# A change to a kernel

A Trainium2 kernel in raw Bass. Each change is traced through the code before it is run; then its result is given, and at the end why.

## The inputs

From the reference program:

~~~python
kernel_name = 'mk_macaron_d1_jaxref_r8_4f4652'
~~~

The reference program's inputs, by name, type and shape:

~~~text
L0_attn_x: float32 [4, 256, 256]
L0_attn_Wr: float32 [256, 256]
L0_attn_Wk: float32 [256, 256]
L0_attn_Wv: float32 [256, 256]
L0_attn_Wg: float32 [256, 256]
L0_attn_Wo: float32 [256, 256]
L0_attn_time_decay: float32 [16, 16]
L0_attn_time_first: float32 [16, 16]
L0_attn_tm_k: float32 [256]
L0_attn_tm_v: float32 [256]
L0_attn_tm_r: float32 [256]
L0_attn_tm_g: float32 [256]
L0_attn_ln_w: float32 [256]
L0_attn_ln_b: float32 [256]
L0_ffn_gate_weight: float32 [16, 256]
L0_ffn_e_score_correction_bias: float32 [16]
L0_ffn_gate_proj: float32 [16, 176, 256]
L0_ffn_up_proj: float32 [16, 176, 256]
L0_ffn_down_proj: float32 [16, 256, 176]
L0_ffn_shared_gate_w: float32 [352, 256]
L0_ffn_shared_up_w: float32 [352, 256]
L0_ffn_shared_down_w: float32 [256, 352]
~~~

## The kernel

This version passes the check below. Parts that the changes do not touch are left out, as marked.

~~~python
from contextlib import ExitStack
import concourse.bass as bass
import numpy as np
from concourse import mybir
F32 = mybir.dt.float32
F32R = mybir.dt.float32r
ALU = mybir.AluOpType
ACT = mybir.ActivationFunctionType
AX_X = mybir.AxisListType.X
P = 128
BATCH, SEQ, C = 4, 256, 256
TOKENS = BATCH * SEQ
HALVES = 2
N = TOKENS // HALVES
HB = BATCH // HALVES
K = C // P
HEADS, D = 16, 16
E, I, GROUPS, TOP_GROUPS, TOP_K, N_SHARED = 16, 176, 4, 2, 6, 2
ROUTE_SCALE = 2.5
EPS = 1e-5
SHARED_TILES = -(-I * N_SHARED // P)
EXPERT_TILES = E * I // P
TILES = SHARED_TILES + EXPERT_TILES
PASSES = 2 * HALVES
STEPS = PASSES * TILES
WCOLS = 2 * K * P + C
TT = N // P
UNITS = K * D
RAW, GR, DR = 3, 3, 5
BR, IR = 2, 3
CR = 3
PR, VR, SR = 3, 4, 3
DOWN_LAG = 2
GU = 2 * K * P
C_HEAD, C_IDENT, C_GATE = 0, P, 2 * P
C_BIAS = C_GATE + K * E
C_RSTE = C_BIAS + E
C_RSTG = C_RSTE + TT * E
C_PAR = C_RSTG + TT * GROUPS
PARAMS = ("time_decay", "time_first", "tm_v", "tm_k", "tm_r", "tm_g", "ln_w", "ln_b")
C_END = C_PAR + K * len(PARAMS)
MIX = ("v", "k", "r", "g")
AT_SPLIT, AT_NORM_B, AT_DECAY = 5, 10, 14
AT_NORM_A, AT_MIX, AT_UNITS, AT_PREP = 2, 3, 6, 7
SLOTS_PER_STEP, SCAN_LAG, READ_LAG, SUM_LAG = 3, 1, 2, 4
SLOTS = UNITS + SUM_LAG
V_AHEAD, CB_AHEAD = 4, 3
AT_OUT = AT_UNITS + -(-SLOTS // SLOTS_PER_STEP)
AT_HALF_OUT = AT_UNITS + (D - 1 + SUM_LAG) // SLOTS_PER_STEP + 1
AT_NORM_O, AT_NORM_F = AT_OUT + 1, AT_OUT + 3
assert AT_NORM_F + 3 < TILES
EARLY, MIDDLE, LATE = range(3)
def norm_places():
    places = {"f1": ((AT_NORM_B, LATE), (AT_NORM_B + 1, MIDDLE))}
    for a in range(HALVES):
        at = TILES * (a + 1)
        places[f"a{a}"] = ((at + AT_NORM_A, EARLY), (at + AT_NORM_A, LATE))
        places[f"o{a}"] = ((at + AT_NORM_O, MIDDLE), (at + AT_NORM_O + 1, EARLY))
        places[f"f{a + 2}"] = ((at + AT_NORM_F, LATE), (at + AT_NORM_F + 1, MIDDLE))
    return places
PLACES = norm_places()
ROUTE_AT = (-1, AT_NORM_B + 2, TILES + AT_NORM_F + 2, 2 * TILES + AT_NORM_F + 2)
def means_at(s, *where):
    return [n for n in PLACES if PLACES[n][0][0] == s and PLACES[n][0][1] in where]
def variances_at(s, *where):
    return [n for n in PLACES if PLACES[n][1][0] == s and PLACES[n][1][1] in where]
def routed_at(s):
    return ROUTE_AT.index(s) if s in ROUTE_AT else None
NORM = {"f0": 0, "f1": 1, "a0": 2, "o0": 3, "f2": 4, "a1": 5, "o1": 6, "f3": 7}
def macaron(nc, x_d, w_d, aw_d, c_d, sums_d, comb_d, out_d):
    ctx = ExitStack()
    with ctx:
        def sb(name, shape, dt=F32):
            return ctx.enter_context(nc.sbuf_tensor(name, shape, dt))
        def pb(name, shape):
            return ctx.enter_context(nc.psum_tensor(name, shape, F32))
        def sem(name):
            return ctx.enter_context(nc.semaphore(name))
        cst = sb("cst", [P, C_END])
        ones_c = sb("ones_c", [P, P])
        sum_j = sb("sum_j", [P, D, P])
        head_ones = cst[:, C_HEAD:C_HEAD + P]
        ident = cst[:, C_IDENT:C_IDENT + P]
        gate_t = cst[:, C_GATE:C_GATE + K * E].rearrange("p (k e) -> p k e", k=K)
        bias = cst[:, C_BIAS:C_BIAS + E]
        def par(name, k):
            at = C_PAR + K * PARAMS.index(name) + k
            return cst[:, at:at + 1]
        eps = sb("eps", [P, 1])
        lam = sb("lam", [P, K])
# ... lines 91 to 98 left out
        w_raw = sb("w_raw", [P, RAW, WCOLS])
        w_hi = sb("w_hi", [P, GR, GU], F32R)
        w_lo = sb("w_lo", [P, GR, GU], F32R)
        d_hi = sb("d_hi", [P, DR, C], F32R)
        d_lo = sb("d_lo", [P, DR, C], F32R)
        h_hi = sb("h_hi", [P, 2, K, N], F32R)
        h_lo = sb("h_lo", [P, 2, K, N], F32R)
        sil = sb("sil", [P, BR, N])
        inter = sb("inter", [P, BR, N])
        in_hi = sb("in_hi", [P, IR, N], F32R)
        in_lo = sb("in_lo", [P, IR, N], F32R)
        cb = sb("cb", [P, CR, N])
        var_t = sb("var_t", [P, N // 32, 32])
        sd = sb("sd", [P, N // 32])
        rsd = sb("rsd", [P, N // 32])
        rstd = sb("rstd", [P, N])
        score = sb("score", [P, TT, E])
        choice = sb("choice", [P, TT, E])
        pair = sb("pair", [P, 2, TT * GROUPS, 2])
        g4 = sb("g4", [P, 8, TT, GROUPS])
        g1 = sb("g1", [P, 8, TT])
        rt = sb("rt", [P, 5, TT, E])
        top8 = sb("top8", [P, TT, 8])
        comb = sb("comb", [P, TT, E])
        comb_t = sb("comb_t", [E, N])
        ha = sb("ha", [P, K, N])
        hf = ha
        xx = sb("xx", [P, K, N])
        xm = sb("xm", [P, 2, K, N])
        xc, sq = xm[:, 0], xm[:, 1]
        xm_hi = sb("xm_hi", [P, 2, K, N], F32R)
        xm_lo = sb("xm_lo", [P, 2, K, N], F32R)
        proj = {m: sb(f"{m}_t", [P, K, N]) for m in MIX}
        vb = sb("vb", [P, VR, N])
        kv = early[:, 0:2 * N].rearrange("p (r t) -> p r t", r=2)
        state = sb("state", [P, SR, N + 1])
        rs = early[:, 2 * N:].rearrange("p (r t) -> p r t", r=PR)
        og, og_hi, og_lo = xm[:, 1], xm_hi[:, 1], xm_lo[:, 1]
        ysb = xm[:, 0]
        Y = pb("Y", [P, K, N])
        G = pb("G", [P, N])
        U = pb("U", [P, N])
        O = pb("O", [P, N])
        A = [pb("A0", [P, N]), pb("A1", [P, N])]
        c_loaded, aw_loaded = sem("c_loaded"), sem("aw_loaded")
        cb_loaded = [sem(f"cb_loaded{i}") for i in range(CR)]
        comb_stored = sem("comb_stored")
        sum_loaded = sem("sum_loaded")
        x_loaded = [sem(f"x_loaded{half}") for half in range(HALVES)]
        w_loaded = [sem(f"w_loaded{i}") for i in range(RAW)]
        ones_set, eps_set, lam_done, decay_done, dt_set, dt_done = (
            sem(n) for n in ("ones_set", "eps_set", "lam_done", "decay_done", "dt_set", "dt_done"))
        state0_set = sem("state0_set")
        aw_hi_done, aw_lo_done = sem("aw_hi_done"), sem("aw_lo_done")
        ln_sum, ln_mean, ln_xc, ln_sq, ln_sqsum, ln_var, ln_turned, ln_sd, ln_rsd, ln_rstd, ln_h = (
            sem(n) for n in ("ln_sum", "ln_mean", "ln_xc", "ln_sq", "ln_sqsum", "ln_var", "ln_turned",
                             "ln_sd", "ln_rsd", "ln_rstd", "ln_h"))
        h_hi_done, h_lo_done = sem("h_hi_done"), sem("h_lo_done")
        w_hi_done, w_lo_done, d_hi_done, d_lo_done = (
            sem(n) for n in ("w_hi_done", "w_lo_done", "d_hi_done", "d_lo_done"))
        g_done, u_done, down_done = sem("g_done"), sem("u_done"), sem("down_done")
        sil_done, up_done, scaled_done = sem("sil_done"), sem("up_done"), sem("scaled_done")
        in_hi_done, in_lo_done, ffn_added = sem("in_hi_done"), sem("in_lo_done"), sem("ffn_added")
        logits_done, tanh_done, route_step, comb_done, comb_tr, comb_t_done = (
            sem(n) for n in ("logits_done", "tanh_done", "route_step", "comb_done", "comb_tr", "comb_t_done"))
        xx_done, xm_done, xm_hi_done, xm_lo_done, proj_mm, proj_out = (
            sem(n) for n in ("xx_done", "xm_done", "xm_hi_done", "xm_lo_done", "proj_mm", "proj_out"))
        gate_sig, ruk_done, r_masked, diag_mm, diag_v = (
            sem(n) for n in ("gate_sig", "ruk_done", "r_masked", "diag_mm", "diag_v"))
        vb_loaded = [sem(f"vb_loaded{i}") for i in range(VR)]
        kv_done, scan_done, rs_done, red_done, o_added, o_gated = (
            sem(n) for n in ("kv_done", "scan_done", "rs_done", "red_done", "o_added", "o_gated"))
        og_hi_done, og_lo_done, wo_mm, y_out, z_step, att_added = (
            sem(n) for n in ("og_hi_done", "og_lo_done", "wo_mm", "y_out", "z_step", "att_added"))
        out_stored = sem("out_stored")
        block = ctx.enter_context(nc.Block())
        def half_x(half):
            return x[:, :, half * N:(half + 1) * N]
        cb_count = {x: ((x % TILES - SHARED_TILES + 1) * P - 1) // I - (x % TILES - SHARED_TILES) * P // I + 1
                    for x in range(STEPS) if x % TILES >= SHARED_TILES}
        def cb_value(s):
            slot = experts_before(s) % CR
            return 16 * sum(c for x, c in cb_count.items() if x <= s and experts_before(x) % CR == slot)
        def over_k(ap):
            return ap.unsqueeze(1).broadcast_to([P, K, N])
        def experts_before(s):
            return s // TILES * EXPERT_TILES + max(0, s % TILES - SHARED_TILES)
        def is_expert(s):
            return s % TILES >= SHARED_TILES
        def slots_of(p, t):
            if p not in (1, 2) or not AT_UNITS <= t < AT_OUT:
                return ()
            first = (t - AT_UNITS) * SLOTS_PER_STEP
            return tuple(n for n in range(first, first + SLOTS_PER_STEP) if n < SLOTS)
        @block.sync
        def _(sp):
            sp.dma_start(half_x(0), x_d[:, :, 0:N]).then_inc(x_loaded[0], 16)
            def load_vb(a, n):
                i = UNITS * a + n
                if n >= UNITS:
                    return
                k, j = divmod(n, D)
                if i >= VR:
                    sp.wait_ge(kv_done, i - VR + 1)
                rows = proj["v"][j::D, k, :]
                sp.dma_start(vb[:, i % VR, :], rows.unsqueeze(1).broadcast_to([P // D, D, N])).then_inc(
                    vb_loaded[i % VR], 16)
            def pieces(s):
                first = (s % TILES - SHARED_TILES) * P
                at = first
                while at < first + P:
                    e = at // I
                    end = min((e + 1) * I, first + P)
                    yield e, at - first, end - first
                    at = end
            def load_cb(s):
                p, t = divmod(s, TILES)
# ... lines 216 to 232 left out
            for s in range(STEPS + V_AHEAD):
                load_cb(s - CB_AHEAD)
                vp, vt = divmod(s - V_AHEAD, TILES)
                if vp in (1, 2) and vt == AT_UNITS:
                    sp.wait_ge(proj_out, K * (len(MIX) * (vp - 1) + 1))
                    for n in range(VR - 1):
                        load_vb(vp - 1, n)
# ... lines 240 to 251 left out
                if s == 3:
                    sp.dma_start(sum_j[:], sums_d).then_inc(sum_loaded, 16)
            for half in range(HALVES):
                for k in range(K):
# ... lines 256 to 259 left out
        def _(pool):
# ... lines 261 to 267 left out
            def split_w(s):
                pool.wait_ge(w_loaded[s % RAW], 16 * (s // RAW + 1))
                pool.wait_ge(w_hi_done, s + 1)
                if s >= GR:
                    pool.wait_ge(u_done, s - GR + 1)
                nc.gpsimd.tensor_tensor(w_lo[:, s % GR, :], w_raw[:, s % RAW, 0:GU],
                                        w_hi[:, s % GR, :].bitcast(F32), ALU.subtract).then_inc(w_lo_done, 1)
            def scale(s):
                n = experts_before(s)
                pool.wait_ge(sil_done, s + 1)
                pool.wait_ge(cb_loaded[n % CR], cb_value(s))
                nc.gpsimd.tensor_tensor(sil[:, s % BR, :], sil[:, s % BR, :], cb[:, n % CR, :],
                                        ALU.mult).then_inc(scaled_done, 1)
            def slot(a, n):
                n -= READ_LAG
                i = UNITS * a + n
                if 0 <= n < UNITS:
                    pool.wait_ge(r_masked, a + 1)
                    pool.wait_ge(scan_done, i + 1)
                    if i >= PR:
                        pool.wait_ge(red_done, i - PR + 1)
                    nc.gpsimd.tensor_tensor(rs[:, i % PR, :], proj["r"][:, n // D, :], state[:, i % SR, 0:N],
                                            ALU.mult).then_inc(rs_done, 1)
            def og_low(a, k):
                pool.wait_ge(og_hi_done, K * a + k + 1)
                nc.gpsimd.tensor_tensor(og_lo[:, k, :], og[:, k, :], og_hi[:, k, :].bitcast(F32),
                                        ALU.subtract).then_inc(og_lo_done, 1)
# ... lines 295 to 313 left out
        def _(act):
            act.dma_start(cst[:], c_d).then_inc(c_loaded, 16)
            def set_decay():
                act.wait_ge(c_loaded, 16)
                nc.scalar.activation(lam[:], cst[:, C_PAR:C_PAR + K], ACT.Exp).then_inc(lam_done, 1)
                act.wait_ge(lam_done, 1)
                nc.scalar.activation(decay[:], lam[:], ACT.Exp, scale=-1.0).then_inc(decay_done, 1)
            def norm_squares(n):
                for k in range(K):
                    act.wait_ge(ln_xc, K * n + k + 1)
                    nc.scalar.activation(sq[:, k, :], xc[:, k, :], ACT.Square).then_inc(ln_sq, 1)
            def norm_root(n):
                act.wait_ge(ln_turned, n + 1)
                if n:
                    act.wait_ge(ln_rsd, n)
                else:
                    act.wait_ge(eps_set, 1)
                nc.scalar.activation(sd[:], var_t[:, :, 0], ACT.Sqrt, bias=eps[:, 0:1]).then_inc(ln_sd, 1)
            def h_high(p):
                act.wait_ge(ln_h, NORM[f"f{p}"] + 1)
                if p >= 2:
                    act.wait_ge(u_done, (p - 1) * TILES)
                nc.scalar.copy(h_hi[:, p % 2], hf[:]).then_inc(h_hi_done, 1)
            def route(p):
                act.wait_ge(logits_done, p + 1)
                if p:
                    act.wait_ge(comb_done, p)
                nc.scalar.activation(score[:], A[0][:, 0:TT * E].rearrange("p (t e) -> p t e", t=TT),
                                     ACT.Tanh, scale=0.5).then_inc(tanh_done, 1)
            def route_out(p):
                act.wait_ge(comb_tr, p + 1)
                if p:
                    act.wait_ge(comb_stored, 16 * p)
                nc.scalar.copy(comb_t[:], A[1][0:E, :]).then_inc(comb_t_done, 1)
            def w_high(s):
                act.wait_ge(w_loaded[s % RAW], 16 * (s // RAW + 1))
                if s >= GR:
                    act.wait_ge(u_done, s - GR + 1)
                nc.scalar.copy(w_hi[:, s % GR, :], w_raw[:, s % RAW, 0:GU]).then_inc(w_hi_done, 1)
            def down_high(s):
                act.wait_ge(w_loaded[s % RAW], 16 * (s // RAW + 1))
                if s >= DR:
                    act.wait_ge(down_done, K * (s - DR + 1))
                nc.scalar.copy(d_hi[:, s % DR, :], w_raw[:, s % RAW, GU:WCOLS]).then_inc(d_hi_done, 1)
            def tile(s):
                act.wait_ge(g_done, s + 1)
                if s >= BR:
                    act.wait_ge(up_done, s - BR + 1)
                nc.scalar.activation(sil[:, s % BR, :], G[:], ACT.Silu).then_inc(sil_done, 1)
            def tile_high(s):
                act.wait_ge(up_done, s + 1)
                if s >= IR:
                    act.wait_ge(down_done, K * (s - IR + 1))
                nc.scalar.copy(in_hi[:, s % IR, :], inter[:, s % BR, :]).then_inc(in_hi_done, 1)
            def mix_high(a, m):
                i = len(MIX) * a + m
                act.wait_ge(xm_done, 2 * (i + 1))
                if i >= 2:
                    act.wait_ge(proj_mm, K * (i - 1))
                if m < 2 and a:
                    act.wait_ge(wo_mm, K * a)
                nc.scalar.copy(xm_hi[:, m % 2], xm[:, m % 2]).then_inc(xm_hi_done, 1)
            def project_out(a, m):
                for k in range(K):
                    i = K * (len(MIX) * a + m) + k
                    act.wait_ge(proj_mm, i + 1)
                    if a:
                        act.wait_ge(o_gated, K)
                    func = ACT.Tanh if MIX[m] == "g" else ACT.Copy
                    nc.scalar.activation(proj[MIX[m]][:, k, :], A[k][:], func,
                                         scale=0.5 if MIX[m] == "g" else 1.0).then_inc(proj_out, 1)
            def og_high(a, k):
                act.wait_ge(o_gated, K * a + k + 1)
                nc.scalar.copy(og_hi[:, k, :], og[:, k, :]).then_inc(og_hi_done, 1)
            def y_copy(a):
                for k in range(K):
                    act.wait_ge(wo_mm, K * a + k + 1)
                    if a:
                        act.wait_ge(ln_xc, K * (NORM["o0"] + 1))
                    nc.scalar.copy(ysb[:, k, :], A[k][:]).then_inc(y_out, 1)
            set_decay()
            norm_squares(0)
# ... lines 396 to 401 left out
            for s in range(STEPS):
# ... lines 403 to 410 left out
                for n in variances_at(s, EARLY, MIDDLE):
                    norm_root(NORM[n])
                if p in (1, 2) and t in (AT_MIX + 2, AT_MIX + 3):
                    project_out(a, 2 * (t - AT_MIX - 2))
                if p in (1, 2) and t == AT_MIX + 2:
                    mix_high(a, 2)
                if (q := routed_at(s)) is not None:
# ... lines 418 to 448 left out
        def _(dve):
            steps = [0]
            def step(ins):
                steps[0] += 1
                ins.then_inc(route_step, 1)
            def so_far():
                dve.wait_ge(route_step, steps[0])
            def norm_source(name):
                kind, i = name[0], int(name[1])
                if kind == "o":
                    dve.wait_ge(y_out, K * (i + 1))
                    return ysb
                if kind == "a":
                    dve.wait_ge(ffn_added, K * (i + 1))
                elif i < 2:
                    dve.wait_ge(x_loaded[i], 16)
                else:
                    dve.wait_ge(att_added, K * (i - 1))
                return half_x(i % HALVES)
            def norm_sum(name):
                n, src = NORM[name], norm_source(name)
                if n:
                    dve.wait_ge(ln_var, n)
                nc.vector.tensor_tensor(sq[:, 0, :], src[:, 0, :], src[:, 1, :], ALU.add).then_inc(ln_sum, 1)
            def norm_center(name):
                n, src = NORM[name], norm_source(name)
                dve.wait_ge(ln_mean, n + 1)
                if n:
                    dve.wait_ge(ln_sq, K * n)
                    dve.wait_ge(ln_h, n)
                for k in range(K):
                    nc.vector.tensor_tensor(xc[:, k, :], src[:, k, :], A[0][:],
                                            ALU.subtract).then_inc(ln_xc, 1)
            def norm_square_sum(name):
                n = NORM[name]
                dve.wait_ge(ln_sq, K * (n + 1))
                nc.vector.tensor_tensor(sq[:, 0, :], sq[:, 0, :], sq[:, 1, :], ALU.add).then_inc(ln_sqsum, 1)
            def norm_turn(name):
                n = NORM[name]
                dve.wait_ge(ln_var, n + 1)
                if n:
                    dve.wait_ge(ln_sd, n)
                nc.vector.transpose(var_t[:].rearrange("p a b -> p (a b)"), A[1][:]).then_inc(ln_turned, 1)
            def norm_scale(name, dst):
# ... lines 493 to 503 left out
                dve.wait_ge(ln_xc, K * (n + 1))
                nc.vector.tensor_tensor(dst, xc, over_k(rstd[:]), ALU.mult).then_inc(ln_h, 1)
            def ffn_scale(p):
                if p:
                    dve.wait_ge(logits_done, p)
                    dve.wait_ge(h_hi_done, p)
                    dve.wait_ge(h_lo_done, p)
                norm_scale(f"f{p}", hf[:])
            def ffn_low(p):
                dve.wait_ge(h_hi_done, p + 1)
                if p >= 2:
                    dve.wait_ge(u_done, (p - 1) * TILES)
                nc.vector.tensor_tensor(h_lo[:, p % 2], hf[:], h_hi[:, p % 2].bitcast(F32),
                                        ALU.subtract).then_inc(h_lo_done, 1)
            def top(values, thr, k, resets, out, t1, t2, cnt):
# ... lines 519 to 525 left out
                step(nc.vector.tensor_tensor_scan(t2.rearrange(flat), resets, t1.rearrange(flat), 0.0,
                                                  ALU.mult, ALU.add))
                so_far()
                step(nc.vector.tensor_tensor(t2, t2, cnt.unsqueeze(2).broadcast_to([P, TT, n]), ALU.add))
                so_far()
                step(nc.vector.scalar_tensor_tensor(out=t1.rearrange(flat), in0=t2.rearrange(flat),
                                                    scalar=float(k), in1=t1.rearrange(flat),
                                                    op0=ALU.is_le, op1=ALU.mult))
                so_far()
                step(nc.vector.tensor_tensor(out, out, t1, ALU.add))
            by_expert = "p t (g i) -> p (t g) i"
            def choose_groups(p):
                dve.wait_ge(tanh_done, p + 1)
                if p:
                    dve.wait_ge(comb_done, p)
                step(nc.vector.tensor_scalar(score[:], score[:], 0.5, 0.5, ALU.mult, ALU.add))
                so_far()
                step(nc.vector.tensor_tensor(choice[:], score[:], bias.unsqueeze(1).broadcast_to([P, TT, E]),
# ... lines 544 to 571 left out
            def choose_experts(p):
# ... lines 573 to 578 left out
                step(nc.vector.tensor_tensor(rt[:, 0].rearrange(by_expert, g=GROUPS),
                                             choice[:].rearrange(by_expert, g=GROUPS), in_group, ALU.mult))
                so_far()
                for tt in range(TT):
                    step(nc.vector.max(out=top8[:, tt, :], in_=rt[:, 0, tt, :]))
                so_far()
            def weigh_experts(p):
                top(rt[:, 0], top8[:, :, TOP_K - 1], TOP_K, cst[:, C_RSTE:C_RSTE + TT * E],
                    rt[:, 1], rt[:, 2], rt[:, 3], g1[:, 5])
                so_far()
                total, scale = g1[:, 5], g1[:, 6]
                step(nc.vector.tensor_tensor(rt[:, 4], rt[:, 1], score[:], ALU.mult))
                so_far()
                step(nc.vector.tensor_reduce(total, rt[:, 4], AX_X, ALU.add))
                so_far()
                step(nc.vector.tensor_scalar(total, total, 1e-20, None, ALU.add))
                so_far()
                step(nc.vector.reciprocal(scale, total))
                so_far()
                step(nc.vector.tensor_tensor(rt[:, 3], rt[:, 4], scale.unsqueeze(2).broadcast_to([P, TT, E]),
                                             ALU.mult))
                so_far()
                if p:
                    dve.wait_ge(comb_tr, p)
                nc.vector.tensor_scalar(comb[:], rt[:, 3], ROUTE_SCALE, None, ALU.mult).then_inc(comb_done, 1)
            def tile(s):
                if is_expert(s):
                    dve.wait_ge(scaled_done, experts_before(s) + 1)
                else:
                    dve.wait_ge(sil_done, s + 1)
                dve.wait_ge(u_done, s + 1)
                if s >= BR:
                    dve.wait_ge(in_lo_done, s - BR + 1)
                nc.vector.tensor_tensor(inter[:, s % BR, :], sil[:, s % BR, :], U[:], ALU.mult).then_inc(up_done, 1)
            def down_low(s):
                dve.wait_ge(d_hi_done, s + 1)
                if s >= DR:
                    dve.wait_ge(down_done, K * (s - DR + 1))
                nc.vector.tensor_tensor(d_lo[:, s % DR, :], w_raw[:, s % RAW, GU:WCOLS],
                                        d_hi[:, s % DR, :].bitcast(F32), ALU.subtract).then_inc(d_lo_done, 1)
            def tile_low(s):
                dve.wait_ge(in_hi_done, s + 1)
                if s >= IR:
                    dve.wait_ge(down_done, K * (s - IR + 1))
                nc.vector.tensor_tensor(in_lo[:, s % IR, :], inter[:, s % BR, :],
                                        in_hi[:, s % IR, :].bitcast(F32), ALU.subtract).then_inc(in_lo_done, 1)
            def add_ffn(p):
                for k in range(K):
                    dve.wait_ge(down_done, K * ((p + 1) * TILES - 1) + k + 1)
                    xk = half_x(p % HALVES)[:, k, :]
                    nc.vector.scalar_tensor_tensor(out=xk, in0=Y[:, k, :], scalar=0.5, in1=xk, op0=ALU.mult,
                                                   op1=ALU.add).then_inc(ffn_added, 1)
            def shift(a):
                h4 = ha[:].rearrange("p k (b t) -> p (k b) t", t=SEQ)
                x4 = xx[:].rearrange("p k (b t) -> p (k b) t", t=SEQ)
                dve.wait_ge(ln_h, NORM[f"a{a}"] + 1)
                nc.vector.tensor_tensor(x4[:, :, 1:SEQ], h4[:, :, 0:SEQ - 1], h4[:, :, 1:SEQ],
                                        ALU.subtract).then_inc(xx_done, 1)
                nc.vector.tensor_tensor(x4[:, :, 0:1], h4[:, :, 1:2], h4[:, :, 0:1],
                                        ALU.subtract).then_inc(xx_done, 1)
            def mix(a, m):
                i = len(MIX) * a + m
                dve.wait_ge(xx_done, 2 * (a + 1))
                if i >= 2:
                    dve.wait_ge(xm_hi_done, i - 1)
                    dve.wait_ge(xm_lo_done, i - 1)
                if m == 1 and a:
                    dve.wait_ge(og_hi_done, K * a)
                    dve.wait_ge(og_lo_done, K * a)
                for k in range(K):
                    nc.vector.scalar_tensor_tensor(
                        out=xm[:, m % 2, k, :], in0=xx[:, k, :], scalar=par(f"tm_{MIX[m]}", k),
                        in1=ha[:, k, :], op0=ALU.mult, op1=ALU.add).then_inc(xm_done, 1)
            def gate(a):
                dve.wait_ge(proj_out, K * len(MIX) * (a + 1))
                nc.vector.tensor_scalar(proj["g"][:], proj["g"][:], 0.5, 0.5, ALU.mult,
                                        ALU.add).then_inc(gate_sig, 1)
            def mix_low(a, m):
                i = len(MIX) * a + m
                dve.wait_ge(xm_hi_done, i + 1)
                if i >= 2:
                    dve.wait_ge(proj_mm, K * (i - 1))
                if m < 2 and a:
                    dve.wait_ge(wo_mm, K * a)
                nc.vector.tensor_tensor(xm_lo[:, m % 2], xm[:, m % 2], xm_hi[:, m % 2].bitcast(F32),
                                        ALU.subtract).then_inc(xm_lo_done, 1)
            def before_units(a):
                dve.wait_ge(proj_out, K * (len(MIX) * a + MIX.index("r") + 1))
                for k in range(K):
                    nc.vector.scalar_tensor_tensor(
                        out=xx[:, k, :], in0=proj["r"][:, k, :], scalar=par("time_first", k),
                        in1=proj["k"][:, k, :], op0=ALU.mult, op1=ALU.mult).then_inc(ruk_done, 1)
                dve.wait_ge(ruk_done, K * (a + 1))
                nc.vector.memset(proj["r"][:].rearrange("p k (b t) -> p (k b) t", t=SEQ)[:, :, 0:1],
                                 0.0).then_inc(r_masked, 1)
            def own_value(a):
                for k in range(K):
                    dve.wait_ge(diag_mm, K * a + k + 1)
                    nc.vector.tensor_tensor(ha[:, k, :], A[k][:], proj["v"][:, k, :],
                                            ALU.mult).then_inc(diag_v, 1)
            def add_diag(a, k):
                i = K * a + k
                dve.wait_ge(red_done, UNITS * a + D * (k + 1))
                dve.wait_ge(diag_v, i + 1)
                nc.vector.tensor_tensor(ysb[:, k, :], O[:], ha[:, k, :], ALU.add).then_inc(o_added, 1)
                dve.wait_ge(o_added, i + 1)
                dve.wait_ge(gate_sig, a + 1)
                nc.vector.tensor_tensor(og[:, k, :], ysb[:, k, :], proj["g"][:, k, :],
                                        ALU.mult).then_inc(o_gated, 1)
            def scan(a, n):
                i = UNITS * a + n
                dve.wait_ge(kv_done, i + 1)
                if i >= SR:
                    dve.wait_ge(rs_done, i - SR + 1)
                nc.vector.tensor_tensor_scan(state[:, i % SR, 1:N + 1], decay_t[:, n // D, :], kv[:, i % 2, :],
                                             0.0, ALU.mult, ALU.add).then_inc(scan_done, 1)
            def outer(a, n):
                i = UNITS * a + n
                if n == 0:
                    dve.wait_ge(proj_out, K * (len(MIX) * a + MIX.index("k") + 1))
                dve.wait_ge(vb_loaded[i % VR], 16 * (i // VR + 1))
                if i >= 2:
                    dve.wait_ge(scan_done, i - 1)
                nc.vector.tensor_tensor(kv[:, i % 2, :], proj["k"][:, n // D, :], vb[:, i % VR, :],
                                        ALU.mult).then_inc(kv_done, 1)
            def slot(a, n):
                if 0 <= n - SCAN_LAG < UNITS:
                    scan(a, n - SCAN_LAG)
                if n < UNITS:
                    outer(a, n)
                if n == D - 1 + SUM_LAG:
                    add_diag(a, 0)
            def out_scale(a):
                norm_scale(f"o{a}", xx[:])
                dve.wait_ge(ln_h, NORM[f"o{a}"] + 1)
                for k in range(K):
                    nc.vector.tensor_scalar(ha[:, k, :], xx[:, k, :], par("ln_w", k), par("ln_b", k),
                                            ALU.mult, ALU.add).then_inc(z_step, 1)
                dve.wait_ge(z_step, K * (a + 1))
                for k in range(K):
                    xk = x[:, k, a * N:(a + 1) * N]
                    nc.vector.tensor_tensor(xk, xk, ha[:, k, :], ALU.add).then_inc(att_added, 1)
            def units_begin():
                dve.wait_ge(dt_done, K)
                dve.wait_ge(state0_set, 1)
                dve.wait_ge(aw_hi_done, 5)
                dve.wait_ge(aw_lo_done, 5)
            def spread_decay():
                dve.wait_ge(decay_done, 1)
                dve.wait_ge(dt_set, 2)
                for k in range(K):
                    nc.vector.tensor_scalar(decay_t[:, k, :], decay_t[:, k, :], decay[:, k:k + 1], None,
                                            ALU.mult).then_inc(dt_done, 1)
            norm_sum("f0")
            norm_center("f0")
# ... lines 734 to 740 left out
            for s in range(STEPS):
                p, t = divmod(s, TILES)
                a, slots = p - 1, slots_of(p, t)
                if p in (1, 2) and t == AT_UNITS:
                    units_begin()
                for n in slots[:2]:
                    slot(a, n)
                if t == DOWN_LAG - 1 and p:
                    add_ffn(p - 1)
                    if p in (1, 2):
# ... lines 751 to 761 left out
                tile(s)
                if p in (1, 2) and t == AT_UNITS:
                    before_units(a)
                for n in slots[2:]:
# ... lines 766 to 777 left out
                if (q := routed_at(s)) is not None:
                    choose_groups(q)
                if (q := routed_at(s - 1)) is not None:
                    weigh_experts(q)
                if p == 0:
                    if t == AT_NORM_B - 1:
                        norm_sum("f1")
                    if 0 <= t - AT_SPLIT < 5:
                        m = t - AT_SPLIT
                        dve.wait_ge(aw_hi_done, m + 1)
                        nc.vector.tensor_tensor(aw_lo[:, m], aw_raw[:, m], aw_hi[:, m].bitcast(F32),
                                                ALU.subtract).then_inc(aw_lo_done, 1)
                    if t == AT_DECAY:
                        spread_decay()
                if p in (1, 2):
                    if t == AT_NORM_A:
                        if a:
                            dve.wait_ge(att_added, K * a)
                        norm_scale(f"a{a}", ha[:])
                        shift(a)
                    if t == AT_MIX:
                        mix(a, 0)
                        mix(a, 1)
                        mix_low(a, 0)
                        mix_low(a, 1)
                    if t == AT_MIX + 1:
                        mix(a, 2)
                        mix(a, 3)
                    if t == AT_MIX + 2:
                        mix_low(a, 2)
                        mix_low(a, 3)
                    if t == AT_PREP:
                        gate(a)
                        own_value(a)
                    if t == AT_OUT - 1:
                        add_diag(a, 1)
                    if t == AT_NORM_O + 1:
                        out_scale(a)
                        norm_sum(f"f{p + 1}")
            add_ffn(PASSES - 1)
        @block.tensor
        def _(pe):
            def three(out, w_h, w_l, m_h, m_l, first, last):
                nc.tensor.matmul(out, w_h, m_h, start=first, stop=False)
                nc.tensor.matmul(out, w_l, m_h, start=False, stop=False)
                return nc.tensor.matmul(out, w_h, m_l, start=False, stop=last)
            def norm_mean(name):
                n = NORM[name]
                pe.wait_ge(ln_sum, n + 1)
                if n:
                    pe.wait_ge(ln_xc, K * n)
                nc.tensor.matmul(A[0][:], ones_c[:], sq[:, 0, :], start=True, stop=True).then_inc(ln_mean, 1)
            def norm_var(name):
                n = NORM[name]
                pe.wait_ge(ln_sqsum, n + 1)
                if n:
                    pe.wait_ge(ln_turned, n)
                nc.tensor.matmul(A[1][:], ones_c[:], sq[:, 0, :], start=True, stop=True).then_inc(ln_var, 1)
            def logits(p):
                pe.wait_ge(ln_h, NORM[f"f{p}"] + 1)
                for tt in range(TT):
                    for k in range(K):
                        mm = nc.tensor.matmul(A[0][:, tt * E:(tt + 1) * E], hf[:, k, tt * P:(tt + 1) * P],
                                              gate_t[:, k, :], start=(k == 0), stop=(k == K - 1))
                mm.then_inc(logits_done, 1)
            def turn_comb(p):
                pe.wait_ge(ln_turned, NORM[f"f{p}"] + 1)
                pe.wait_ge(comb_done, p + 1)
                for tt in range(TT):
                    mm = nc.tensor.transpose(A[1][0:E, tt * P:(tt + 1) * P], comb[:, tt], ident)
                mm.then_inc(comb_tr, 1)
            def gate_up(s, gu):
                p = s // TILES
                bank, done, free = ((G, g_done, sil_done), (U, u_done, up_done))[gu]
                pe.wait_ge(w_lo_done, s + 1)
                if s % TILES == 0:
                    pe.wait_ge(h_hi_done, p + 1)
                    pe.wait_ge(h_lo_done, p + 1)
                if s:
                    pe.wait_ge(free, s)
                for k in range(K):
                    at = (gu * K + k) * P
                    mm = three(bank[:], w_hi[:, s % GR, at:at + P], w_lo[:, s % GR, at:at + P],
                               h_hi[:, p % 2, k, :], h_lo[:, p % 2, k, :], k == 0, k == K - 1)
                mm.then_inc(done, 1)
            def down(s):
                p, t = divmod(s, TILES)
                pe.wait_ge(d_lo_done, s + 1)
                pe.wait_ge(in_hi_done, s + 1)
                pe.wait_ge(in_lo_done, s + 1)
                if t == 0 and p:
                    pe.wait_ge(ffn_added, K * p)
                for c in range(K):
                    cols = slice(c * P, (c + 1) * P)
                    mm = three(Y[:, c, :], d_hi[:, s % DR, cols], d_lo[:, s % DR, cols],
                               in_hi[:, s % IR, :], in_lo[:, s % IR, :], t == 0, t == TILES - 1)
                    mm.then_inc(down_done, 1)
            def project(a, m):
                i = len(MIX) * a + m
                pe.wait_ge(xm_hi_done, i + 1)
                pe.wait_ge(xm_lo_done, i + 1)
                pe.wait_ge(aw_lo_done, m + 1)
                for c in range(K):
                    if m == 0:
                        pe.wait_ge(ln_turned, NORM[f"a{a}"] + 1)
                    else:
                        pe.wait_ge(proj_out, K * (i - 1) + c + 1)
                    for k in range(K):
                        cols = slice(c * P, (c + 1) * P)
                        mm = three(A[c][:], aw_hi[:, m, k, cols], aw_lo[:, m, k, cols],
                                   xm_hi[:, m % 2, k, :], xm_lo[:, m % 2, k, :], k == 0, k == K - 1)
                    mm.then_inc(proj_mm, 1)
            def diag(a):
                pe.wait_ge(ruk_done, K * (a + 1))
                for k in range(K):
                    pe.wait_ge(proj_out, K * len(MIX) * (a + 1))
                    nc.tensor.matmul(A[k][:], head_ones, xx[:, k, :], start=True, stop=True).then_inc(diag_mm, 1)
            def slot(a, n):
                n -= SUM_LAG
                if not 0 <= n < UNITS:
                    return
                i = UNITS * a + n
                k, j = divmod(n, D)
                pe.wait_ge(rs_done, i + 1)
                if j == 0 and K * a + k:
                    pe.wait_ge(o_added, K * a + k)
                nc.tensor.matmul(O[:], sum_j[:, j, :], rs[:, i % PR, :], start=(j == 0),
                                 stop=(j == D - 1)).then_inc(red_done, 1)
            def out_project(a):
                pe.wait_ge(diag_v, K * (a + 1))
                for k in range(K):
                    pe.wait_ge(og_hi_done, K * a + k + 1)
                    pe.wait_ge(og_lo_done, K * a + k + 1)
                    for c in range(K):
                        cols = slice(c * P, (c + 1) * P)
                        mm = three(A[c][:], aw_hi[:, 4, k, cols], aw_lo[:, 4, k, cols],
                                   og_hi[:, k, :], og_lo[:, k, :], k == 0, k == K - 1)
                        if k == K - 1:
                            mm.then_inc(wo_mm, 1)
            def others(s, where):
                p, t = divmod(s, TILES)
                a = p - 1
                for n in means_at(s, where):
                    if n[0] != "o":
                        pe.wait_ge(tanh_done, p + 1)
                    norm_mean(n)
                for n in variances_at(s, where):
                    if n[0] != "o":
                        pe.wait_ge(comb_t_done, p + 1)
                    norm_var(n)
                if where == MIDDLE and (q := routed_at(s)) is not None:
                    logits(q)
                if where == LATE and (q := routed_at(s - 2)) is not None:
                    turn_comb(q)
                if where != EARLY and p in (1, 2) and t in (AT_MIX + 2, AT_MIX + 3):
                    project(a, 2 * (t - AT_MIX - 2) + (where == LATE))
                if where == LATE and p in (1, 2):
                    if t == AT_PREP:
                        pe.wait_ge(sum_loaded, 16)
                        diag(a)
                    if t == AT_OUT:
                        out_project(a)
            pe.wait_ge(ones_set, 1)
            norm_mean("f0")
            norm_var("f0")
            pe.wait_ge(c_loaded, 16)
            logits(0)
            for s in range(STEPS + DOWN_LAG):
                p, t = divmod(s, TILES)
                a, slots = p - 1, slots_of(p, t)
                if s < STEPS:
                    gate_up(s, 0)
                    others(s, EARLY)
                for n in slots[:1]:
                    slot(a, n)
                if s >= DOWN_LAG:
                    down(s - DOWN_LAG)
                if s >= STEPS:
                    continue
                others(s, MIDDLE)
                for n in slots[1:2]:
                    slot(a, n)
                gate_up(s, 1)
                for n in slots[2:]:
                    slot(a, n)
                others(s, LATE)
def constants():
    c = np.zeros((P, C_END), np.float32)
    head = np.arange(P) // D
    c[:, C_HEAD:C_HEAD + P] = head[:, None] == head[None, :]
    c[:, C_IDENT:C_IDENT + P] = np.eye(P)
    sums = np.zeros((P, D, P), np.float32)
    for j in range(D):
        sums[:, j, :] = (head[:, None] == head[None, :]) & (np.arange(P) % D == j)[None, :]
    c[:, C_RSTE:C_RSTE + TT * E] = np.arange(TT * E) % E != 0
    c[:, C_RSTG:C_RSTG + TT * GROUPS] = np.arange(TT * GROUPS) % GROUPS != 0
    return c, sums
def kernel(**inputs):
# ... lines 976 to 980 left out
    def rows(shared, routed):
        return np.concatenate([shared, pad, routed.reshape(E * I, C)])
# ... lines 983 to 985 left out
    w = np.concatenate([gate.reshape(TILES, P, K * P), up.reshape(TILES, P, K * P), down], axis=2)
    aw = np.stack([a[f"attn_W{m}"].T.reshape(K, P, C).transpose(1, 0, 2) for m in (*MIX, "o")], axis=1)
    c, sums = constants()
    c[:, C_GATE:C_GATE + K * E] = a["ffn_gate_weight"].T.reshape(K, P, E).transpose(1, 0, 2).reshape(P, K * E)
# ... lines 990 to 994 left out
    for name, v in (("x", x), ("w", w), ("aw", aw), ("consts", c), ("sums", sums)):
        v = np.ascontiguousarray(v)
        arrays[f"in_{name}_dram"] = v
        args.append(nc.dram_tensor(f"in_{name}_dram", v.shape, mybir.dt.from_np(v.dtype), kind="ExternalInput").ap())
    args.append(nc.dram_tensor("comb_dram", (E, N), F32, kind="Internal").ap())
    args.append(nc.dram_tensor("out_0_dram", (P, K, TOKENS), F32, kind="ExternalOutput").ap())
# ... lines 1001 to 1005 left out
~~~

## The check

Each version is built for the chip and then run in the instruction-level simulator with its race detector on. The run must end, and the outputs must be finite and agree with the reference within bounds. A version can fail by a data race, a semaphore race, a deadlock, NaN or inf, wrong values, a read of memory that it has not written, or a refusal by the build. The simulator fills memory that was never written with NaN and refuses most reads of bytes that still belong to an earlier tile. The race detector takes semaphore waits and drains, with what follows from them, as order. Queue order serves between TensorE's matmuls and transposes, except in the row-tile case below; on another engine it does not order a compute instruction's write after an earlier compute instruction's read, whatever the distance. It also counts as data races, when nothing orders them, two engines on one PSUM bank and 32-partition quadrant, reads included; two matmuls from different row tiles of one tiling mode into one bank and quadrant; and two Pool instructions in which different Q7 cores both read or both write the same 16 partitions, the cores being counted from each operand's start partition. A wait on an engine's compute instruction covers its earlier compute instructions. Most reads of SBUF or PSUM bytes last written under another tensor's name are refused, padding included.

## Change 1, to the kernel above

~~~diff
--- before.py
+++ after.py
@@ -136,10 +136,10 @@
         og, og_hi, og_lo = xm[:, 1], xm_hi[:, 1], xm_lo[:, 1]
         ysb = xm[:, 0]
         Y = pb("Y", [P, K, N])
-        G = pb("G", [P, N])
-        U = pb("U", [P, N])
-        O = pb("O", [P, N])
+        G = [pb("G0", [P, N]), pb("G1", [P, N])]
+        U = [pb("U0", [P, N]), pb("U1", [P, N])]
         A = [pb("A0", [P, N]), pb("A1", [P, N])]
+        O = A[1]
         c_loaded, aw_loaded = sem("c_loaded"), sem("aw_loaded")
         cb_loaded = [sem(f"cb_loaded{i}") for i in range(CR)]
         comb_stored = sem("comb_stored")
@@ -359,7 +359,7 @@
                 act.wait_ge(g_done, s + 1)
                 if s >= BR:
                     act.wait_ge(up_done, s - BR + 1)
-                nc.scalar.activation(sil[:, s % BR, :], G[:], ACT.Silu).then_inc(sil_done, 1)
+                nc.scalar.activation(sil[:, s % BR, :], G[s % 2][:], ACT.Silu).then_inc(sil_done, 1)
             def tile_high(s):
                 act.wait_ge(up_done, s + 1)
                 if s >= IR:
@@ -609,7 +609,7 @@
                 dve.wait_ge(u_done, s + 1)
                 if s >= BR:
                     dve.wait_ge(in_lo_done, s - BR + 1)
-                nc.vector.tensor_tensor(inter[:, s % BR, :], sil[:, s % BR, :], U[:], ALU.mult).then_inc(up_done, 1)
+                nc.vector.tensor_tensor(inter[:, s % BR, :], sil[:, s % BR, :], U[s % 2][:], ALU.mult).then_inc(up_done, 1)
             def down_low(s):
                 dve.wait_ge(d_hi_done, s + 1)
                 if s >= DR:
@@ -671,11 +671,9 @@
                 dve.wait_ge(ruk_done, K * (a + 1))
                 nc.vector.memset(proj["r"][:].rearrange("p k (b t) -> p (k b) t", t=SEQ)[:, :, 0:1],
                                  0.0).then_inc(r_masked, 1)
-            def own_value(a):
-                for k in range(K):
-                    dve.wait_ge(diag_mm, K * a + k + 1)
-                    nc.vector.tensor_tensor(ha[:, k, :], A[k][:], proj["v"][:, k, :],
-                                            ALU.mult).then_inc(diag_v, 1)
+            def own_value(a, k):
+                dve.wait_ge(diag_mm, K * a + k + 1)
+                nc.vector.tensor_tensor(ha[:, k, :], A[0][:], proj["v"][:, k, :], ALU.mult).then_inc(diag_v, 1)
             def add_diag(a, k):
                 i = K * a + k
                 dve.wait_ge(red_done, UNITS * a + D * (k + 1))
@@ -808,7 +806,8 @@
                         mix_low(a, 3)
                     if t == AT_PREP:
                         gate(a)
-                        own_value(a)
+                    if AT_PREP <= t < AT_PREP + K:
+                        own_value(a, t - AT_PREP)
                     if t == AT_OUT - 1:
                         add_diag(a, 1)
                     if t == AT_NORM_O + 1:
@@ -853,11 +852,11 @@
                 if s % TILES == 0:
                     pe.wait_ge(h_hi_done, p + 1)
                     pe.wait_ge(h_lo_done, p + 1)
-                if s:
-                    pe.wait_ge(free, s)
+                if s >= 2:
+                    pe.wait_ge(free, s - 1)
                 for k in range(K):
                     at = (gu * K + k) * P
-                    mm = three(bank[:], w_hi[:, s % GR, at:at + P], w_lo[:, s % GR, at:at + P],
+                    mm = three(bank[s % 2][:], w_hi[:, s % GR, at:at + P], w_lo[:, s % GR, at:at + P],
                                h_hi[:, p % 2, k, :], h_lo[:, p % 2, k, :], k == 0, k == K - 1)
                 mm.then_inc(done, 1)
             def down(s):
@@ -887,11 +886,13 @@
                         mm = three(A[c][:], aw_hi[:, m, k, cols], aw_lo[:, m, k, cols],
                                    xm_hi[:, m % 2, k, :], xm_lo[:, m % 2, k, :], k == 0, k == K - 1)
                     mm.then_inc(proj_mm, 1)
-            def diag(a):
-                pe.wait_ge(ruk_done, K * (a + 1))
-                for k in range(K):
-                    pe.wait_ge(proj_out, K * len(MIX) * (a + 1))
-                    nc.tensor.matmul(A[k][:], head_ones, xx[:, k, :], start=True, stop=True).then_inc(diag_mm, 1)
+            def diag(a, k):
+                pe.wait_ge(sum_loaded, 16)
+                pe.wait_ge(ruk_done, K * a + k + 1)
+                pe.wait_ge(proj_out, K * len(MIX) * (a + 1))
+                if k:
+                    pe.wait_ge(diag_v, K * a + k)
+                nc.tensor.matmul(A[0][:], head_ones, xx[:, k, :], start=True, stop=True).then_inc(diag_mm, 1)
             def slot(a, n):
                 n -= SUM_LAG
                 if not 0 <= n < UNITS:
@@ -899,8 +900,11 @@
                 i = UNITS * a + n
                 k, j = divmod(n, D)
                 pe.wait_ge(rs_done, i + 1)
-                if j == 0 and K * a + k:
-                    pe.wait_ge(o_added, K * a + k)
+                if j == 0:
+                    pe.wait_ge(sum_loaded, 16)
+                    pe.wait_ge(proj_out, K * len(MIX) * (a + 1))
+                    if k:
+                        pe.wait_ge(o_added, K * a + k)
                 nc.tensor.matmul(O[:], sum_j[:, j, :], rs[:, i % PR, :], start=(j == 0),
                                  stop=(j == D - 1)).then_inc(red_done, 1)
             def out_project(a):
@@ -910,6 +914,8 @@
                     pe.wait_ge(og_lo_done, K * a + k + 1)
                     for c in range(K):
                         cols = slice(c * P, (c + 1) * P)
+                        if c:
+                            pe.wait_ge(o_added, K * (a + 1))
                         mm = three(A[c][:], aw_hi[:, 4, k, cols], aw_lo[:, 4, k, cols],
                                    og_hi[:, k, :], og_lo[:, k, :], k == 0, k == K - 1)
                         if k == K - 1:
@@ -932,9 +938,8 @@
                 if where != EARLY and p in (1, 2) and t in (AT_MIX + 2, AT_MIX + 3):
                     project(a, 2 * (t - AT_MIX - 2) + (where == LATE))
                 if where == LATE and p in (1, 2):
-                    if t == AT_PREP:
-                        pe.wait_ge(sum_loaded, 16)
-                        diag(a)
+                    if AT_PREP <= t < AT_PREP + K:
+                        diag(a, t - AT_PREP)
                     if t == AT_OUT:
                         out_project(a)
             pe.wait_ge(ones_set, 1)
~~~

### Trace

1. The hunks in order.
 - PSUM names: `G` and `U` become lists of two [P, N] tensors. The separate `O` goes, and `O = A[1]`.
 - ACT `tile`: reads `G[s % 2]`.
 - DVE `tile`: reads `U[s % 2]`.
 - `own_value(a, k)`: one k per call, reads `A[0]`, writes `ha[:, k]`, increments `diag_v`.
 - DVE loop: `own_value` now runs at t = 7 and t = 8.
 - `gate_up`: wait becomes `free >= s - 1` from s = 2; output is `bank[s % 2]`.
 - `diag(a, k)`: writes `A[0]` only, with waits on `sum_loaded`, `ruk_done`, `proj_out`, and on `diag_v` if k.
 - PE `slot`: at j == 0 it waits on `sum_loaded` and `proj_out`, and on `o_added` only if k.
 - `out_project`: `o_added` wait before each c = 1 write.
 - PE `others`: `diag` at t = 7 and 8; the `sum_loaded` wait moves out of it.

2. Constants. SHARED_TILES = 3 and EXPERT_TILES = 2816/128 = 22, so TILES = 25 and STEPS = 100. UNITS = 32 and SLOTS = 36, so AT_OUT = 6 + 12 = 18, AT_NORM_O = 19, AT_NORM_F = 21.

3. PSUM space. N = 512, so [P, N] fp32 is 2 KiB, one bank. Y takes 2 banks, G0, G1, U0, U1 take 4, A0 and A1 take 2. The sum is 8 banks, 16384 bytes per partition, exactly the 8 banks of the Trainium skill's PSUM page. Every `pb` in the printed text is counted; lines 91 to 98 are left out, but they stand among the SBUF declarations. It fits exactly.

4. G and U rotation. s = 0 writes G0 and s = 1 writes G1, neither with a wait; nothing used those banks before. s = 2 writes G0 and waits `sil_done >= 1`, which is ACT `tile(0)`, the reader of G0. s = 50 waits 49: tiles 0 to 48, and tile 48 read G0. s = 99 waits 98: tile 97 read G1. U uses `up_done` with the same arithmetic, and `up_done` is incremented by the DVE instruction that reads `U[s % 2]`. The readers wait `g_done >= s + 1` and `u_done >= s + 1`. While ACT reads one G bank, PE may write only the other, so no bank collision arises.

5. Does a buffer elsewhere depend on the tighter old wait? PE can now be a tile further ahead. `w_hi` and `w_lo` slots are guarded by `u_done >= s - GR + 1`; `sil` by `up_done >= s - BR + 1`; `inter` by `in_lo_done >= s - BR + 1`; `in_hi`, `in_lo`, `d_hi`, `d_lo` by `down_done`; `h_hi` and `h_lo` by `u_done >= (p - 1) * TILES`. All name the real reader, not `gate_up`'s old wait. The w_raw refill lines are left out; w_raw is read by ACT, Pool and DVE, none of which changed there.

6. Who else uses A[1] while it is O? PE `slot(n)` acts on unit n - 4, so the first is slot 4 at t = 7 (slots 3, 4, 5; slot 4 in MIDDLE) and the last is slot 35 at t = 17. Other A[1] writers: `norm_var` for a at t = 2, for o at t = 20, for f at t = 22, for f0 before the loop, for f1 in pass 0; `turn_comb` at s = 1, 14, 50 and 75; `project` at t = 5 and 6; `out_project` at t = 18. None falls within t = 7 MIDDLE to t = 17 of passes 1 and 2. `diag` no longer touches A[1]. So each accumulation group of 16 (start at j == 0) stands alone in its bank, and no other `start=True` clears its bits.

7. First O write against the earlier reader. The last contents of A[1] are `project(a, 3)` c = 1, read by ACT `project_out`, which increments `proj_out`. Unit 0 waits `proj_out >= 8 * (a + 1)`: 8 for a = 0, 16 for a = 1. That counts all four projections with both k. The dropped wait `o_added >= 2` at a = 1, k = 0: the O reader `add_diag(0, 1)` is covered because `out_project(0)` waited `o_added >= 2` on the same PE queue long before. Closed.

8. Does that new `proj_out` wait close a cycle? PE sits at step 7 MIDDLE, before `gate_up(7, 1)`. ACT must pass `project_out(a, 3)` without needing u_done for step 7. Its call is in a left-out ACT line. The existing shape is equal: `project(a, 2)` at t = 6 MIDDLE already waits for `project_out(a, 1)` before `gate_up(6, 1)`. The printed even call uses t in (5, 6) for m = 0 and 2, so m = 1 and 3 most naturally share a line one step apart. The unseen line is not grounds for a fault, and the printed pattern leaves room for the wait.

9. Group k = 1. Unit 16 is slot 20, at t = 12 after `gate_up(12, 1)`; it waits `o_added >= K * a + 1`. DVE's `add_diag(a, 0)` runs at slot 19 in `slots[:2]` of step 12, waits `red_done >= 32 * a + 16` (unit 15, PE slot 19, MIDDLE of step 12) and `diag_v >= 2 * a + 1`. `own_value(a, 0)` was at t = 7. PE reaches slot 19 before slot 20, so no cycle. The read of O finishes before `o_added` rises, so PE's write and DVE's read of the bank are ordered.

10. `diag` and `own_value` on A[0]. `diag(a, 0)` at t = 7 LATE waits `ruk_done >= 2a + 1` (xx[:, 0] written by `before_units` at t = 6) and `proj_out >= 8(a + 1)` (ACT has read A[0]). DVE step 7 then runs `own_value(a, 0)` on `diag_mm >= 2a + 1`. `diag(a, 1)` at t = 8 LATE waits `diag_v >= 2a + 1`, so the overwrite follows the read; it waits `ruk_done >= 2a + 2`. `own_value(a, 1)` waits `diag_mm >= 2a + 2`. For a = 1 the values are 3, 3, 3, 4, 4. All match.

11. Does DVE stalling at the end of step 8 block PE? PE step 8 LATE needs `gate_up(8, 1)`, whose `up_done >= s - 1` concerns tile s - 2, and units 2 to 4. Unit 4 needs `scan` 4, issued in DVE slot 5 at t = 7. All precede `own_value(a, 1)` in DVE order. No cycle.

12. Buffers kept one step longer. xx is rewritten by `out_scale` at t = 20, after DVE's wait on `diag_mm`. `proj["v"]` is rewritten by `project_out(1, 0)` after `o_gated >= 2`, which follows `own_value(0, 1)` through `add_diag`'s `diag_v` wait. `ha[:, 1]` was last read by `mix`; `gate(a)` waits `proj_out` at t = 7, which follows xm, its splits and the projections. Next use of `ha` is `add_diag(a, 1)` at t = 17, then `out_scale`.

13. `out_project` at t = 18 LATE. c = 0 writes A[0] after `diag_v >= 2(a + 1)`, the last A[0] read. c = 1 writes A[1] after `o_added >= 2(a + 1)`, the last O read, from `add_diag(a, 1)` at DVE t = 17; that waits for slot 35 in PE step 17, earlier than this point. With k outer and c inner the two groups lie in different banks.

14. `sum_loaded`. The wait now stands before the first read of `sum_j` in `slot` at j == 0. The DMA is issued at SP s == 3 and has its own semaphore with one increment of 16. No wait on `sum_loaded` can be met by another increment.

15. Operands. `A[0][:]` is the one PSUM input of the `own_value` instruction, `U[s % 2][:]` the one of `tile`; both are legal on VectorE. `O[:]` is the A1 tensor, so its bytes keep one name. Later A[0] writers (`norm_mean("o")`) follow `ln_sum`, which follows `y_out`.

16. Weighing. No printed line leaves a hazard. The riskiest new access is unit 0's `start=True` write into A[1], closed by `pe.wait_ge(proj_out, K * len(MIX) * (a + 1))`; its residual risk is the unseen position of ACT's `project_out(a, 3)`. The exactly full PSUM is the second risk. The forecast is that the version passes.

Verdict before the run: it passes the check (chance of passing: 88 in 100).

### Result

The version passed the check.

## Why change 1 passed

A near version failed with a data race:

~~~text
PsumBankConflict: PSUM bank conflict (core 0): DVE READ(A1) and the earlier PE WRITE(A1) both use PSUM bank 7, partitions 0-31, and nothing orders them: the earlier instruction is PE instruction #897 and engine DVE is only synchronized with PE instructions through #874.
Prior Instruction I-6349 :  PE Matmult out=[dt.float32@A1_set:[[512, 128], [1, 512]]] in=[dt.float32r@xm_hi_set+1024:[[2048, 128], [1, 512]], dt.float32r@aw_lo_set+2176:[[2560, 128], [1, 128]]] start_tensor_calc=False stop_tensor_calc=False tile_size=(128, 128) tile_position=(0, 0) 
[cut]
~~~

From that version to this one:

~~~diff
--- before.py
+++ after.py
@@ -915,4 +915,6 @@
                     for c in range(K):
                         cols = slice(c * P, (c + 1) * P)
+                        if c:
+                            pe.wait_ge(o_added, K * (a + 1))
                         mm = three(A[c][:], aw_hi[:, 4, k, cols], aw_lo[:, 4, k, cols],
                                    og_hi[:, k, :], og_lo[:, k, :], k == 0, k == K - 1)
~~~

The riskiest place is `out_project`. With `O = A[1]`, the last reader of that bank before `out_project` is `add_diag(a, 1)`, which reads `O[:]` on VectorE. The old guard `pe.wait_ge(diag_v, K * (a + 1))` was enough while `own_value` read `A[k]` and O had its own bank. `own_value` now reads only `A[0]`, so `diag_v` says nothing about `add_diag(a, 1)`. The k = 0 waits `og_hi_done` and `og_lo_done >= K * a + 1` follow only `add_diag(a, 0)`. The line that holds is `pe.wait_ge(o_added, K * (a + 1))` before each c = 1 write; `o_added` is incremented by the very instruction that reads O.

The near version differs only by lacking that wait. Its message names a PE write to A1 with `xm_hi_set+1024`, which is `og_hi[:, 0]`, and `aw_lo_set+2176` = 4·512 + 128, that is m = 4, k = 0, c = 1: the second matmul of `three`. The DVE read of A1 is likely `add_diag(a, 1)`; its instruction is cut off. Bank 7 agrees with eight banks, A1 last. The rule, from the check and the Trainium skill's PSUM page, is that two engines on one bank and quadrant must be ordered, reads included.

On a chip. No chip run of this version is shown, and a pass in the simulator leaves that open.

The trace in hindsight. The forecast was right. Step 13 decided it: it named `add_diag(a, 1)` as the last O read and `o_added >= 2(a + 1)` as the order before c = 1, the very wait whose absence failed the near version. The final step nevertheless ranked unit 0's write as riskiest.

One step is false. Step 12 says "Next use of `ha` is `add_diag(a, 1)` at t = 17"; that holds for `ha[:, 1]` only, since `add_diag(a, 0)` reads `ha[:, 0]` at t = 12.

Step 8 rested on a guess about the left-out call of `project_out(a, 3)`, and step 3 left lines 91 to 98 uncounted. The pass settles both doubts for the simulator: no deadlock, and PSUM fits.

To carry over. When a PSUM accumulator is moved into a bank that another matmul group later overwrites, check that the later group's first write to that bank waits on the accumulator's last reader. A wait that covered the bank's former reader may no longer do so.
